# A change to a kernel

A Trainium2 kernel in raw Bass. Each change is traced through the code before it is run; then its result is given, and at the end why.

## The inputs

The reference program's inputs, by name, type and shape:

~~~text
L0_attn_x: float32 [4, 256, 256]
L0_attn_Wq: float32 [256, 256]
L0_attn_Wkv_down: float32 [64, 256]
L0_attn_Wk_up: float32 [256, 64]
L0_attn_Wv_up: float32 [256, 64]
L0_attn_Wo: float32 [256, 256]
L0_ffn_w_fc: float32 [1024, 256]
L0_ffn_w_proj: float32 [256, 1024]
~~~

## The kernel

This version passes the check below. Parts that the changes do not touch are left out, as marked.

~~~python
import concourse.bass as bass
from concourse import mybir
from contextlib import ExitStack
B, T, C, L, H, F = 4, 256, 256, 64, 16, 1024
HD = C // H
P = 128
WINDOW, SINK = 64, 4
TT_ = T // P
CC = C // P
FC = F // P
G = 4
NT = H // G
BLK = 64
LN_EPS, FFN_EPS = 1e-5, 1e-6
BIAS_ROWS = BLK + 2 * H + SINK
# ... lines 16 to 21 left out
def layer_kernel(nc, x, wq, wkv, wku, wvu, wo, wfc, wproj, c_idf, c_idb, c_mask0, c_mask1,
# ... lines 23 to 29 left out
    with ctx:
# ... lines 31 to 41 left out
        bias = sb("bias", [BIAS_ROWS, 2 * H + 1, P], bf16)
        mov = sb("mov", [BIAS_ROWS, T], bf16)
# ... lines 44 to 81 left out
        un = sb("un", [P, 2], fp32)
# ... lines 83 to 98 left out
        lat = sb("lat", [P, T], fp16)
        latS = sb("latS", [P, H, SINK], fp16)
        QH = sb("QH", [P, 2, 2, T], fp16)
        QL = sb("QL", [P, 2, 2, T], fp16)
        KH = sb("KH", [P, NT, T], fp16)
        KL = sb("KL", [P, NT, T], fp16)
        BDH = sb("BDH", [P, 2, H * SINK], fp16)
# ... lines 106 to 114 left out
        E = sb("E", [P, G, NT, T], fp32)
        ES = sb("ES", [2 * H * SINK, T], fp32)
        rden = sb("rden", [P, CC, T], fp32)
        y = sb("y", [P, CC, T], fp32)
        yhT = sb("yhT", [P, CC, T], fp16)
        ylT = sb("ylT", [P, CC, T], fp16)
# ... lines 121 to 136 left out
        aux = ctx.enter_context(nc.psum_tensor("aux", [P, 512], fp32))
        acc = ctx.enter_context(nc.psum_tensor("acc", [P, 512], fp32))
        ps_wq, ps_wkv = ring[2][:, 1, :], aux[:, T:T + CC * L]
# ... lines 140 to 149 left out
        bounds = sem("bounds"); rsqs = sem("rsqs"); roots = sem("roots"); scales = sem("scales"); undo = sem("undo")
        w_abs = [sem(f"w_abs{n}") for n in range(2)]; w_tot = sem("w_tot"); means = sem("means"); w_thr = sem("w_thr"); w_sign = [sem(f"w_sign{n}") for n in range(2)]; w_tern = sem("w_tern")
        dve_pro = sem("dve_pro")
# ... lines 153 to 162 left out
        s2 = stage("s2", 4); s2s = stage("s2s", 1); ex = stage("ex", 4); exs = stage("exs", 1)
        pv = stage("pv", CC); rden_ok = stage("rden_ok", CC); y_ok = stage("y_ok", CC)
        yh_ok = stage("yh_ok", CC); yl_ok = stage("yl_ok", CC); mm_wo = stage("mm_wo", 1)
        fc = stage("fc", TT_); gelu = stage("gelu", TT_); gT_ok = [stage(f"gT_ok{i}", 32) for i in range(TT_)]; gh_ok = stage("gh_ok", TT_); glo_ok = stage("glo_ok", TT_)
        sth_ok = stage("sth_ok", 2 * TT_); varh = stage("varh", TT_); row_h = stage("row_h", 2); a2_ok = stage("a2_ok", 1)
        pr = stage("pr", TT_); ffn_ok = stage("ffn_ok", TT_)
        fcT_ok = sem("fcT_ok"); prT_ok = sem("prT_ok"); sparks = sem("sparks"); last_xa = sem("last_xa"); mm_last = sem("mm_last"); last_ok = sem("last_ok"); last_out = sem("last_out")
        att_ok = stage("att_ok", 1); xa_ok = stage("xa_ok", 1); o_ok = stage("o_ok", 1)
        def wait(eng, st, b, k=None):
            s, per = st
            v = b * per + (per if k is None else k)
            if v > 0:
                eng.wait_ge(s, v)
        def lat_bank(f):
            return slot("lat", f)[:, 0, 0:T] if f > 1 else aux[:, 0:T]
        x_v = x.rearrange("b (i p) c -> b p i c", p=P)
        out_v = out.rearrange("b (i p) c -> b p i c", p=P)
        def projection_slots(f):
            return [("f_q", f, 0, [(q_ok, f, 1)]), ("f_k", f, 0, [(kl_ok, f, 1)]),
                    ("f_v", f, 0, [(v_ok, f, 1), (vs_ok, f, 1), (red1s, f, 1)])]
        def maxima_slot(f, r):
            return [("f_p1", f, r, [(red1, f, r + 1)])]
        def score_slots(b, rounds):
            return [("p2", b, r, [(ex, b, r + 1)]) for r in rounds]
        def fc_slot(a, i):
            return [("fc", a, i, [(gelu, a, i + 1)])]
        ORDER = [("f_tr", 0, 0, [])] + projection_slots(0)
        for r in range(4):
            ORDER += maxima_slot(0, r)
        for b in range(B):
            f, a = b + 1, b - 1
            second = [("F2", a, 0, [(ffn_ok, a, TT_)])]
            if 0 < b and f < B:
                q_slot, k_slot, v_slot = projection_slots(f)
# ... lines 197 to 203 stand in the diff
                ORDER += maxima_slot(f, 0) + maxima_slot(f, 1)
                ORDER += fc_slot(b, 0) + maxima_slot(f, 2) + maxima_slot(f, 3) + fc_slot(b, 1)
                ORDER += fc_slot(f, 0) + fc_slot(f, 1) if f == B - 1 else []
            else:
                ORDER += [("F2", b, 0, [])]
        AT = {(name, b, i): n for n, (name, b, i, _) in enumerate(ORDER)}
        def slot(name, b, i=0):
            return ring[(AT[(name, b, i)] + 2) % 3]
        block = ctx.enter_context(nc.Block())
        @block.sync
        def _(sp):
            sp.dma_start(xin[:, 0], x_v[0]).then_inc(ld_x[0], 16)
            sp.dma_start(idf[:], c_idf).then_inc(ld_id, 16)
            for w, dst, n in ((wku, wku_r, 2), (wvu, wvu_r, 3)):
                for d in range(2):
                    sp.dma_start(dst[:, :, d, :], w.rearrange("(c p) k -> p c k", p=P)).then_inc(ld_w[n], 16)
            sp.dma_start(xin[:, 1], x_v[1]).then_inc(ld_x1, 16)
            sp.dma_start(wfc_r[:], wfc.rearrange("(c p) k -> p c k", p=P)).then_inc(ld_wf, 16)
            for dst, src in ((gmask, c_gmask), (vsmask, c_vsmask), (idb, c_idb), (mask0, c_mask0),
                             (mask1, c_mask1), (msink, c_msink)):
                view = dst[:].bitcast(mybir.dt.uint16) if dst.dtype == bf16 else dst[:]
                sp.dma_start(view, src).then_inc(ld_front, 16)
            sp.dma_start(wpr_r[:], wproj.rearrange("(c p) k -> p c k", p=P)).then_inc(ld_wp, 16)
            for dst, src in ((mov, c_mov), (bias, c_bias), (vsones, c_vsones)):
                view = dst[:].bitcast(mybir.dt.uint16) if dst.dtype == bf16 else dst[:]
                sp.dma_start(view, src).then_inc(ld_const, 16)
            def rows_turned(n):
                wait(sp, mm_q, n - 3)
                wait(sp, fc, n - 3)
                for ok, src, dst in ((xh_ok, xh, xhT), (xl_ok, xl, xlT)):
                    wait(sp, ok, n - 1)
                    sp.dma_start_transpose(dst[:, n % 3].rearrange("p i c n -> p (i c) n"), flat(src)).then_inc(xT_ok[0], 16)
# ... lines 236 to 350 left out
        def _(act):
# ... lines 352 to 378 left out
            def output_weights():
                act.wait_ge(w_tr, 3)
                nc.scalar.activation(woT[:, 0], ps_wo.rearrange("p (c k) -> p c k", c=CC), ACT.Copy, scale=sc[:, 4:5]).then_inc(w_ev, 1)
            def weight_signs(n, quarter, until):
                act.wait_ge((ld_wf, ld_wp)[n], 16)
                k = FC * C // 4
                nc.scalar.activation(signs[:, n, quarter * k:until * k], flat((wfc_r, wpr_r)[n])[:, quarter * k:until * k], ACT.Sign).then_inc(w_sign[n], until - quarter)
            def weight_magnitudes(n):
                act.wait_ge(w_sign[n], 4)
                k = FC * C // N_SUM
                w = flat((wfc_r, wpr_r)[n])
                for c in range(N_SUM):
                    nc.scalar.activation(w[:, c * k:(c + 1) * k], w[:, c * k:(c + 1) * k], ACT.Abs,
                                         accum_out=wsum[:, n, c:c + 1]).then_inc(w_abs[n], 1)
            def hidden(b, i):
                wait(act, fc, b, i + 1)
                if i == 0:
                    wait(act, a1_ok, b)
                    wait(act, glo_ok, b - 2)
                    wait(act, varh, b - 2)
                nc.scalar.activation(gl[:, b % 2, i, :], flat(slot("fc", b, i)), ACT.Gelu, scale=a1[:, b % 2, i:i + 1]).then_inc(gelu[0], 1)
            def first_rows_high():
                act.wait_ge(tr_x, 1)
                nc.scalar.activation(xhT[:, 0], slot("f_tr", 0)[:, 0, :].rearrange("p (i c n) -> p i c n", i=TT_, c=CC), ACT.Copy).then_inc(xh_0, 1)
            def rows_high(n):
                wait(act, xn_ok, n)
                wait(act, xT_ok, n - 2)
                nc.scalar.activation(xh[:], xn[:], ACT.Copy).then_inc(xh_ok[0], 1)
            def hidden_high(b, i):
                wait(act, gelu, b, i + 1)
                if b == 0:
                    act.wait_ge(means, 2)
# ... lines 411 to 416 stand in the diff
            def exponentials(b, r):
                tp, gp = divmod(r, 2)
                wait(act, s2, b, r + 1)
                if r == 0:
                    wait(act, pv, b - 1)
                nc.scalar.activation(E[:, 2 * gp:2 * gp + 2, 2 * tp:2 * tp + 2, :].rearrange("p g t q -> p g (t q)"), slot("p2", b, r)[:],
                                     ACT.Exp, scale=un[:, 0:1]).then_inc(ex[0], 1)
            def latents_high(f):
                wait(act, mm_lat, f)
                wait(act, mm_v, f - 1)
                nc.scalar.activation(lat[:], lat_bank(f), ACT.Copy).then_inc(lath_ok[0], 1)
                nc.scalar.activation(latS[:], lat_bank(f)[:, 0:SINK].unsqueeze(1).to_broadcast([P, H, SINK]),
                                     ACT.Copy).then_inc(lath_ok[0], 1)
            def queries_high(f):
                wait(act, mm_q, f)
                wait(act, q_ok, f - 2)
                nc.scalar.activation(flat(QH[:, f % 2]), slot("f_q", f)[:, 0, :], ACT.Copy).then_inc(qh_ok[0], 1)
            def keys_high(f):
                wait(act, mm_k, f)
                wait(act, s2, f - 1)
                nc.scalar.activation(flat(KH), flat(slot("f_k", f)), ACT.Copy, scale=KV_SCALE).then_inc(kh_ok[0], 1)
            def values_moved(f):
                wait(act, mm_v, f)
                wait(act, pv, f - 2)
                nc.scalar.activation(V[:, f % 2].rearrange("p j m s d -> p (j m) s d")[:, :, 0:3:2, :], flat(slot("f_v", f))[:, 0:3 * C]
                                     .rearrange("p (m s d) -> p m s d", s=2, d=HD), ACT.Copy, scale=KV_SCALE).then_inc(v_ok[0], 1)
            def attended_high(b, c):
                wait(act, y_ok, b, c + 1)
                if c == 0:
                    wait(act, mm_wo, b - 1)
                nc.scalar.activation(yhT[:, c, :], y[:, c, :], ACT.Copy).then_inc(yh_ok[0], 1)
            def ffn_scaled(b, i):
                wait(act, pr, b)
                wait(act, a2_ok, b)
                if i == 0:
                    wait(act, xa_ok, b - 1)
                src = acc[:, i * C:(i + 1) * C] if b == 1 else slot("F2", b)[:, i, 0:C]
                nc.scalar.activation(ffn[:, i, :], src, ACT.Copy, scale=a2[:, i:i + 1]).then_inc(ffn_ok[0], 1)
            def attended(b):
                wait(act, mm_wo, b)
                wait(act, o_ok, b - 1)
                nc.scalar.activation(att[:], acc[:].rearrange("p (i c) -> p i c", i=TT_), ACT.Copy, scale=un[:, 1:2]).then_inc(att_ok[0], 1)
            def table_ahead(b, function):
                done = 2 * b + (function == ACT.Exp)
                if done:
                    act.wait_ge(sparks, done)
                nc.scalar.activation(spark[:, 1:2], spark[:, 0:1], function).then_inc(sparks, 1)
            down_weights()
            first_rows_high()
            query_weights()
            up_weights()
            latents_high(0)
            output_weights()
# ... lines 470 to 479 stand in the diff
            for b in range(B):
                f, a = b + 1, b - 1
                if b + 2 < B:
                    next_rows(b + 2)
# ... lines 484 to 496 stand in the diff
                    hidden_high(b, 0)
                    hidden_high(b, 1)
                if b > 1:
                    ffn_scaled(a, 0)
                    ffn_scaled(a, 1)
                exponentials(b, 2)
                exponentials(b, 3)
                if b == 1:
                    rows_high(b + 2)
                    ffn_scaled(a, 0)
# ... lines 507 to 516 stand in the diff
                    hidden(b, 0)
                    attended_high(b, 1)
                    hidden_high(b, 0)
                    hidden(b, 1)
                    hidden_high(b, 1)
                    if f == B - 1:
                        hidden(f, 0)
                        hidden(f, 1)
                    table_ahead(b, ACT.Exp)
                else:
                    attended_high(b, 0)
                    attended_high(b, 1)
        @block.vector
        def _(dve):
            pro = [0]
            def did_pro(ins):
                pro[0] += 1
                ins.then_inc(dve_pro, 1)
            def settle_pro():
                dve.wait_ge(dve_pro, pro[0])
            def squared_norms(k, part):
                dve.wait_ge(w_sqtot, k + 1)
                nc.vector.tensor_scalar(sq[:, part], acc[:, 0:10].rearrange("p (a c) -> p a c", a=5)[:, part, 0], LEAST, None, ALU.max).then_inc(bounds, 1)
            def scale_factors(k, part):
                dve.wait_ge(rsqs, k + 1)
                nc.vector.tensor_scalar(sc[:, part], rsq[:, part], NORM, None, ALU.mult).then_inc(scales, 1)
            def undo_factors():
                dve.wait_ge(roots, 2)
                did_pro(nc.vector.tensor_scalar(rr[:, 0:1], root[:, 0:1], root[:, 2:3], 1.0 / (NORM ** 2 * HD ** 0.5), ALU.mult, ALU.mult))
                did_pro(nc.vector.tensor_scalar(rr[:, 1:2], root[:, 4:5], root[:, 3:4], NORM ** -2, ALU.mult, ALU.mult))
                settle_pro()
                nc.vector.tensor_scalar(un[:], rr[:], root[:, 1:2], 1.0 / (NORM * KV_SCALE), ALU.mult, ALU.mult).then_inc(undo, 1)
# ... lines 549 to 612 left out
            def row_norm(n):
                wait(dve, rstd1, n)
                wait(dve, var1, n)
                if n:
                    dve.wait_ge(tr_x, 1)
                wait(dve, xh_ok, n - 2)
                wait(dve, xl_ok, n - 2)
                for i in range(TT_):
                    nc.vector.tensor_scalar(xn[:, i, :], xin[:, n % 2, i, :], mv1[:, n % 2, i, 0:1], rs1[:, i:i + 1],
                                            ALU.subtract, ALU.mult).then_inc(xn_ok[0], 1)
# ... lines 623 to 625 left out
            def rows_low(n):
                wait(dve, xn_ok, n)
                wait(dve, xh_ok, n - 1)
                wait(dve, xT_ok, n - 2)
                nc.vector.tensor_tensor(xl[:], xn[:], xh[:], ALU.subtract).then_inc(xl_ok[0], 1)
# ... lines 631 to 634 left out
            def queries(f):
                wait(dve, qh_ok, f)
                nc.vector.tensor_tensor(flat(QL[:, f % 2]), slot("f_q", f)[:, 0, :], flat(QH[:, f % 2]), ALU.subtract).then_inc(q_ok[0], 1)
            def keys_low(f):
                wait(dve, kh_ok, f)
                nc.vector.scalar_tensor_tensor(out=flat(KL), in0=flat(slot("f_k", f)), scalar=KV_SCALE,
                                               in1=flat(KH), op0=ALU.mult, op1=ALU.subtract).then_inc(kl_ok[0], 1)
            def sink_keys(f, low_half):
                st, done = (kl_ok, bdl_ok) if low_half else (kh_ok, bdh_ok)
                wait(dve, st, f)
                src = KL if low_half else KH
                for u in range(2):
                    o = (BDL if low_half else BDH)[:, u, 2 * u * SINK:]
                    o = bass.AP(o.tensor, o.offset, [o.ap[0], [SINK, 2], [NT * SINK, G], [1, SINK]])
                    nc.vector.tensor_tensor(o, src[:, 2 * u:2 * u + 2, 0:SINK].unsqueeze(2).to_broadcast([P, 2, G, SINK]),
                                            gmask[:].unsqueeze(1).unsqueeze(3).to_broadcast([P, 2, G, SINK]), ALU.mult).then_inc(done[0], 1)
# ... lines 651 to 659 left out
            def maxima(f, r):
                wait(dve, s1, f, r + 1)
                i, gp = divmod(r, 2)
                nc.vector.tensor_reduce(out=mx[:, i, 8 * gp:8 * gp + 8], in_=slot("f_p1", f, r)[:].rearrange("p a (t k) -> p (a t) k", t=NT),
# ... lines 664 to 674 left out
            def maxima_moved(b):
                wait(dve, mT, b)
                wait(dve, s2, b - 1)
                nc.vector.tensor_copy(mov[BLK:BLK + 2 * H, :], aux[BLK:BLK + 2 * H, 0:T // 2].bitcast(bf16)).then_inc(mT_ok[0], 1)
# ... lines 679 to 691 left out
            def normalised(b, c):
                wait(dve, pv, b, c + 1)
                o = (acc, aux)[c]
                nc.vector.reciprocal(rden[:, c, :], o[:, T:2 * T]).then_inc(rden_ok[0], 1)
# ... lines 696 to 699 left out
                nc.vector.tensor_tensor(y[:, c, :], o[:, 0:T], rden[:, c, :], ALU.mult).then_inc(y_ok[0], 1)
            def attended_low(b, c):
                wait(dve, yh_ok, b, c + 1)
                if c == 0:
                    wait(dve, mm_wo, b - 1)
                nc.vector.tensor_tensor(ylT[:, c, :], y[:, c, :], yhT[:, c, :], ALU.subtract).then_inc(yl_ok[0], 1)
            def last_sum(b, i):
                wait(dve, pr, b, i + 1)
                wait(dve, a2_ok, b)
                wait(dve, ld_res, b)
                wait(dve, o_ok, b - 1)
                nc.vector.scalar_tensor_tensor(out=xff[:, i, :], in0=slot("F2", b)[:, i, 0:C], scalar=a2[:, i:i + 1],
                                               in1=xres[:, i, :], op0=ALU.mult, op1=ALU.add).then_inc(last_xa, 1)
            def last_result(b, i):
                dve.wait_ge(mm_last, i + 1)
                wait(dve, st_out, b - 1)
                dve.wait_ge(last_xa, TT_)
                nc.vector.scalar_tensor_tensor(out=ob[:, i, :], in0=(aux, acc)[i][:, 0:C], scalar=un[:, 1:2],
                                               in1=xff[:, i, :], op0=ALU.mult, op1=ALU.add).then_inc(last_ok, 1)
            row_stats(0)
            squared_norms(0, UPPER)
            row_norm(0)
            scale_factors(0, UPPER)
            row_stats(1)
            squared_norms(1, LOWER)
            down_weights_low()
            first_rows_low()
            scale_factors(1, LOWER)
            query_weights_low()
            key_weights_low()
            latents_low(0)
# ... lines 731 to 736 stand in the diff
            maxima(0, 0)
            sink_values(0)
            sink_row_maxima(0)
            maxima(0, 1)
# ... lines 741 to 747 stand in the diff
                if f == B:
                    hidden_low(a, 0)
# ... lines 750 to 759 stand in the diff
                    latents_low(1)
                    queries(1)
                    row_norm(2)
                elif b == 1:
                    second_ternary(0)
                    latents_low(2)
                    queries(2)
                    second_ternary(1)
                    second_centred()
                    hidden_low(0, 0)
                    hidden_low(0, 1)
                    row_stats(3)
                elif b == 2:
                    hidden_low(1, 0)
                    latents_low(3)
                    queries(3)
                    hidden_low(1, 1)
                    hidden_stats(1, 0)
                    hidden_stats(1, 1)
                if f < B:
                    sink_keys(f, False)
                    keys_low(f)
                    sink_keys(f, True)
                    if b == 0:
                        rows_low(2)
                    if b == 1:
                        row_norm(3)
                        hidden_stats(0, 0)
                        hidden_stats(0, 1)
                        rows_low(3)
                    normalised(b, 0)
# ... lines 791 to 816 left out
        def _(pe):
# ... lines 818 to 820 left out
            def take(name, b, i=0):
                n = taken[0]
                taken[0] += 1
                assert ORDER[n][:3] == (name, b, i), (ORDER[n][:3], name, b, i)
                if n >= 3:
                    for st, at, k in ORDER[n - 3][3]:
                        wait(pe, st, at, k)
                    if n == 3:
                        pe.wait_ge(xl_0, 1)
                    if n == 4:
                        pe.wait_ge(w_lo, N_LO)
                return ring[(n + 2) % 3]
# ... lines 833 to 836 left out
            def weights_in():
# ... lines 838 to 843 left out
                for c in range(CC):
                    last = nc.tensor.transpose(ps_wkv[:, c * L:(c + 1) * L], wkv_r[:, c * P:(c + 1) * P], idf[0:L, 0:L])
                last.then_inc(w_tr, 1)
                weight_norms(0, UPPER)
                for n, (w, dst) in enumerate(((wku_r, ps_wku), (wvu_r, ps_wvu))):
                    pe.wait_ge(ld_w[2 + n], 32)
                    for h in range(CC):
                        last = nc.tensor.transpose(dst[:, h * P:(h + 1) * P], w[:, h].rearrange("p d l -> p (d l)"), idf[:])
                last.then_inc(w_tr, 1)
            def output_weights_in():
                pe.wait_ge(ld_w[4], 16)
                for c in range(CC):
                    for h in range(CC):
                        last = nc.tensor.transpose(ps_wo[:, c * C + h * P:c * C + (h + 1) * P], wo_r[:, h, c * P:(c + 1) * P], idf[:])
                last.then_inc(w_tr, 1)
# ... lines 859 to 869 left out
            def transposed_rows():
                s = take("f_tr", 0)
                for i in range(TT_):
                    wait(pe, xn_ok, 0, i + 1)
                    for c in range(CC):
                        last = nc.tensor.transpose(s[:, 0, i * C + c * P:i * C + (c + 1) * P], xn[:, i, c * P:(c + 1) * P], idf[:])
                last.then_inc(tr_x, 1)
            def latents(f):
# ... lines 878 to 884 left out
                o = take("lat", f)[:, 0, 0:T] if f > 1 else aux[:, 0:T]
                for n, (x_half, w_half) in enumerate(HALVES):
                    for c in range(CC):
                        last = nc.tensor.matmul(o.rearrange("p (i n) -> p i n", i=TT_), wkvT[:, w_half, c].rearrange("p d l -> p (d l)"), (xhT, xlT)[x_half][:, f % 3, :, c, :],
                                                start=(n == 0 and c == 0), stop=(n == 2 and c == CC - 1))
                last.then_inc(mm_lat[0], 1)
            def q_products(f):
                if f == 0:
                    pe.wait_ge(w_ev, 2)
                s = take("f_q", f)
                for u in range(2):
                    for n, (x_half, w_half) in enumerate(((0, 0), (1, 0), (0, 1))):
                        if f == 0 and u == 0 and w_half:
                            pe.wait_ge(w_lo, 3)
                        for c in range(CC):
                            last = nc.tensor.matmul(s[:, 0, u * T:(u + 1) * T].rearrange("p (i n) -> p i n", i=TT_),
                                                    wqT[:, w_half, c, u * P:(u + 1) * P], (xhT, xlT)[x_half][:, f % 3, :, c, :],
                                                    start=(n == 0 and c == 0), stop=(n == 2 and c == CC - 1), skip_group_check=True)
                last.then_inc(mm_q[0], 1)
            def k_products(f):
# ... lines 905 to 909 left out
                s = take("f_k", f)
                for t in range(NT):
                    if f == 0 and t == 2:
                        pe.wait_ge(w_lo, N_V)
                    for w_half in range(2):
                        last = nc.tensor.matmul(s[:, t // 2, (t % 2) * T:(t % 2 + 1) * T],
                                                wkT[:, w_half, t % 2, t // 2 * G:t // 2 * G + G].rearrange("p g e d -> p (g e d)"), lat[:],
                                                start=(w_half == 0), stop=(w_half == 1), skip_group_check=True)
                last.then_inc(mm_k[0], 1)
            def v_products(f):
                s = take("f_v", f)
                for j in range(3):
                    for w_half in range(2):
                        last = nc.tensor.matmul(s[:, j // 2, (j % 2) * C:(j % 2 + 1) * C], lat[:, BLK * j:BLK * j + P],
                                                wvT[:, w_half], start=(w_half == 0), stop=(w_half == 1), skip_group_check=True)
                for w_half in range(2):
                    for d in range(2):
                        nc.tensor.matmul(s[BLK * d:BLK * d + BLK, 1, C:C + P], latS[:].rearrange("p h s -> p (h s)"), wvT[:, w_half, d * P:(d + 1) * P],
                                         start=(w_half == 0), stop=(w_half == 1), skip_group_check=True)
                sink_maxima(f, s[:, 1, 512 - TT_ * H * SINK:512]).then_inc(mm_v[0], 1)
            def sink_maxima(f, o):
# ... lines 931 to 934 left out
                nc.tensor.matmul(o[:, 0:H * SINK], idb[:], msink[:], start=True, stop=False, skip_group_check=True)
                for i in range(TT_):
                    for u in range(2):
                        last = nc.tensor.matmul(o[:, i * H * SINK:(i + 1) * H * SINK], QH[:, f % 2, u, i * P:(i + 1) * P], BDH[:, u, :],
                                                start=False, stop=(u == 1), skip_group_check=True)
                return last
            def window_maxima(f, r):
# ... lines 942 to 944 left out
                s = take("f_p1", f, r)
                i, gp = divmod(r, 2)
                for a in range(2):
                    nc.tensor.matmul(s[:, a, :].rearrange("p (t k) -> p t k", t=NT), idb[:],
                                     (mask0, mask1)[i][:].unsqueeze(1).to_broadcast([P, NT, P]), start=True, stop=False, skip_group_check=True)
                for t in range(NT):
                    for q0, n, k0 in (((0, P, 0),), ((P, BLK, BLK), (P + BLK, BLK, P)))[i]:
                        for a in range(2):
                            g = 32 * (2 * gp + a)
                            last = nc.tensor.matmul(s[q0 % P:q0 % P + n, a, P * t:P * t + P], QH[g:g + 32, f % 2, t // 2, q0:q0 + n], KH[g:g + 32, t, k0:k0 + P],
                                                    start=False, stop=True, skip_group_check=True)
                last.then_inc(s1[0], 1)
            def window_maxima_paired(f, i):
                pair = (take("f_p1", f, 2 * i), take("f_p1", f, 2 * i + 1))
                for s in pair:
                    for a in range(2):
                        nc.tensor.matmul(s[:, a, :].rearrange("p (t k) -> p t k", t=NT), idb[:],
                                         (mask0, mask1)[i][:].unsqueeze(1).to_broadcast([P, NT, P]), start=True, stop=False, skip_group_check=True)
                for t in range(NT):
                    for q0, n, k0 in (((0, P, 0),), ((P, BLK, BLK), (P + BLK, BLK, P)))[i]:
                        for g in range(G):
                            last = nc.tensor.matmul(pair[g // 2][q0 % P:q0 % P + n, g % 2, P * t:P * t + P], QH[32 * g:32 * g + 32, f % 2, t // 2, q0:q0 + n],
                                                    KH[32 * g:32 * g + 32, t, k0:k0 + P], start=False, stop=True, skip_group_check=True)
                last.then_inc(s1[0], 2)
            def fc_tile(b, i):
                pe.wait_ge(fcT_ok, 16)
                s = take("fc", b, i)
                for n in range(2):
                    for m, (c, src) in enumerate([(c, src) for src in (xhT, xlT) for c in range(CC)]):
                        last = nc.tensor.matmul(s[:, n, :].rearrange("p (k n) -> p k n", n=P), src[:, b % 3, i, c, :], fcT[:, 4 * n:4 * n + 4, c, :],
                                                start=(m == 0), stop=(m == 2 * CC - 1))
                last.then_inc(fc[0], 1)
            def maxima_transposed(b):
                wait(pe, m_ok, b)
                wait(pe, y_ok, b - 1)
                if b == 0:
                    wait(pe, latl_ok, 0)
                for i in range(TT_):
                    last = nc.tensor.transpose(aux[BLK:BLK + 2 * H, 0:T // 2].bitcast(bf16)[:, i * P:(i + 1) * P],
                                               mhl[:, i].rearrange("p a h -> p (a h)"), idb[:])
                last.then_inc(mT[0], 1)
            def sink_scores(b):
                wait(pe, mT_ok, b)
                wait(pe, q_ok, b)
                wait(pe, bdl_ok, b)
                if b == 0:
                    pe.wait_ge(ld_const, N_CONST)
                n = H * SINK
                for d in range(2):
                    nc.tensor.matmul(aux[d * n:(d + 1) * n, 0:T], bias[:, 2 * H, 0:n], mov[:], start=True, stop=False, skip_group_check=True)
                for u in range(2):
                    for K, q in ((BDH, QH), (BDH, QL), (BDL, QH)):
                        for d in range(2):
# ... lines 998 to 1022 stand in the diff
                    for j in range(2):
                        for a in range(2):
                            hm = NT * (2 * gp + a) + 2 * tp + j
                            nc.tensor.matmul(s[:, a, T * j:T * j + BLK], bias[:, hm, :], mov[:, 0:BLK],
                                             start=(j == 0), stop=False, skip_group_check=True)
                            nc.tensor.matmul(s[:, a, T * j + BLK:T * j + T], bias[:, H + hm, :], mov[:, BLK:T],
                                             start=False, stop=False, skip_group_check=True)
                for j in range(2):
                    t = 2 * tp + j
                    for q0, n, k0 in ((0, P, 0), (P, BLK, BLK), (P + BLK, BLK, P)):
                        for K, q in ((KH, QH), (KH, QL), (KL, QH)):
                            for g in range(G):
                                last = nc.tensor.matmul(pair[g // 2][:, g % 2, T * j + q0:T * j + q0 + n], K[32 * g:32 * g + 32, t, k0:k0 + P],
                                                        q[32 * g:32 * g + 32, b % 2, t // 2, q0:q0 + n], start=False, stop=True, skip_group_check=True)
                last.then_inc(s2[0], 2)
            def second_product(b, i, o):
                wait(pe, gT_ok[i], b)
                pe.wait_ge(prT_ok, 16)
                if b == 1 and i == 0:
                    wait(pe, att_ok, b)
                for k in range(FC):
                    for src in (ghT, gloT):
                        last = nc.tensor.matmul(o.rearrange("p (c n) -> p c n", n=P), src[:, i, k, :], prT[:, :, k, :],
                                                start=((i == 0 or b != 1) and k == 0 and src is ghT),
                                                stop=(k == FC - 1 and src is gloT), skip_group_check=True)
                last.then_inc(pr[0], 1)
            def values(b, c):
                n = H * SINK
                wait(pe, ex, b, 2 * c + 2)
                if c == 0:
                    wait(pe, vs_ok, b)
                    wait(pe, v_ok, b)
# ... lines 1055 to 1060 left out
                    for part, w in enumerate((vs, vsones)):
                        for d, o in enumerate((acc, aux)):
                            nc.tensor.matmul(o[:, part * T:(part + 1) * T], w[d * n:(d + 1) * n].rearrange("p h d -> p (h d)"), ES[d * n:(d + 1) * n],
                                             start=(part == 0), stop=False, skip_group_check=True)
                for s in range(2):
                    for q0, m, j in ((0, P, 0), (P, BLK, 1), (P + BLK, BLK, 2)):
                        for part in range(2):
                            for k in range(4):
                                t, g = 2 * c + s, k
                                w = pair_ones[:, s:s + 2, :] if part else V[:, b % 2, j, 4 * c + k, s:s + 2, :]
                                last = nc.tensor.matmul((acc, aux)[c][32 * k:32 * k + 32, part * T + q0:part * T + q0 + m], w.rearrange("p a d -> p (a d)"),
                                                        E[:, g, t, q0:q0 + m], start=False, stop=True, skip_group_check=True)
                last.then_inc(pv[0], 1)
            def output_product(b):
                wait(pe, yh_ok, b)
                wait(pe, yl_ok, b)
                for j in range(TT_):
                    for n, (y_half, w_half) in enumerate(HALVES):
                        for c in range(CC):
                            last = nc.tensor.matmul(acc[:, j * C:(j + 1) * C], (yhT, ylT)[y_half][:, c, j * P:(j + 1) * P], woT[:, w_half, c, :],
                                                    start=(n == 0 and c == 0), stop=(n == 2 and c == CC - 1), skip_group_check=True)
                last.then_inc(mm_wo[0], 1)
            def last_output_product(b):
                for c in range(CC):
                    wait(pe, yh_ok, b, c + 1)
                    wait(pe, yl_ok, b, c + 1)
                    if c == 0:
                        wait(pe, y_ok, b)
                    for j, o in enumerate((aux, acc)):
                        for n, (y_half, w_half) in enumerate(HALVES):
                            last = nc.tensor.matmul(o[:, 0:C], (yhT, ylT)[y_half][:, c, j * P:(j + 1) * P], woT[:, w_half, c, :],
                                                    start=(n == 0 and c == 0), stop=(n == 2 and c == CC - 1), skip_group_check=True)
                        if c == CC - 1:
                            last.then_inc(mm_last, 1)
            kept_busy(8, ring[0][:, 0, :])
            weights_in()
            transposed_rows()
            weight_norms(1, LOWER)
            output_weights_in()
            kept_busy(2, ring[0][:, 0, :])
            latents(0)
            q_products(0)
            k_products(0)
            v_products(0)
            for r in range(4):
                window_maxima(0, r)
                kept_busy(2, aux)
            weight_totals(0)
            kept_busy(4, aux)
            for b in range(B):
                f, a = b + 1, b - 1
                maxima_transposed(b)
                if 0 < b and f < B:
                    latents(f)
# ... lines 1115 to 1126 stand in the diff
                    if f < B:
                        k_products(f)
                    if b == 2:
                        second_product(1, 0, acc[:, 0:C])
                        second_product(1, 1, acc[:, C:2 * C])
                    if f == B:
                        bank = take("F2", a)
                        for i in range(TT_):
                            second_product(a, i, bank[:, i, 0:C])
                    window_scores_paired(b, 1)
                if f < B:
                    values(b, 0)
                    if b == 1:
                        bank = take("F2", 0)
                        for i in range(TT_):
                            second_product(0, i, bank[:, i, 0:C])
                    v_products(f)
                    window_maxima_paired(f, 0)
                    values(b, 1)
                    fc_tile(b, 0)
                    window_maxima_paired(f, 1)
                    fc_tile(b, 1)
                    if f == B - 1:
                        fc_tile(f, 0)
                        fc_tile(f, 1)
                    output_product(b)
                else:
                    values(b, 0)
                    values(b, 1)
                    last_bank = take("F2", b)
                    for i in range(TT_):
                        second_product(b, i, last_bank[:, i, 0:C])
                    last_output_product(b)
def shape_constants():
# ... lines 1161 to 1166 left out
    q, j = np.arange(T)[:, None], np.arange(T)[None, :]
# ... lines 1168 to 1170 left out
    p, n = np.arange(P)[:, None] % BLK, np.arange(P)[None, :]
    k["c_mask1"] = bf16_bits(np.where((n > p) & (n <= p + BLK), 0.0, MASKED))
    sink = np.where(np.arange(SINK)[None, :] <= q - WINDOW, 0.0, MASKED)
    k["c_msink"] = bf16_bits(np.tile(sink[0:P], (1, H)))
    bias = np.zeros((BIAS_ROWS, 2 * H + 1, P), np.float32)
    for hm in range(H):
        bias[0:BLK, hm] = mask[0:BLK, 0:P]
        bias[0:BLK, H + hm] = mask[BLK:P, 0:P]
        for n in (hm, H + hm):
            bias[BLK + hm, n] = bias[BLK + H + hm, n] = 1.0
        bias[BLK + hm, 2 * H, hm * SINK:(hm + 1) * SINK] = 1.0
        bias[BLK + H + hm, 2 * H, hm * SINK:(hm + 1) * SINK] = 1.0
        for s in range(SINK):
            bias[BLK + 2 * H + s, 2 * H, hm * SINK + s] = MASKED
    k["c_bias"] = bf16_bits(bias)
    mov = np.zeros((BIAS_ROWS, T), np.float32)
    mov[0:BLK] = np.tile(np.eye(BLK), (1, T // BLK))
    mov[BLK + 2 * H:] = (sink != 0).T
    k["c_mov"] = bf16_bits(mov)
    p = np.arange(P)
    k["c_gmask"] = (p[:, None] // 32 == np.arange(G)[None, :]).astype(np.float32)
    hm = np.arange(H * SINK) // SINK
    own = (8 * (hm % NT // 2) + 2 * (hm // NT) + hm % 2)[:, None] == np.arange(H)[None, :]
# ... lines 1194 to 1198 left out
def kernel(**inputs):
# ... lines 1200 to 1208 left out
    args.append(nc.dram_tensor("out_0", (B, T, C), mybir.dt.float32, kind="ExternalOutput").ap())
# ... lines 1210 to 1212 left out
~~~

## The check

Each version is built for the chip and then run in the instruction-level simulator with its race detector on. The run must end, and the outputs must be finite and agree with the reference within bounds. A version can fail by a data race, a semaphore race, a deadlock, NaN or inf, wrong values, a read of memory that it has not written, or a refusal by the build. The simulator fills memory that was never written with NaN and refuses most reads of bytes that still belong to an earlier tile. The race detector takes semaphore waits and drains, with what follows from them, as order. Queue order serves between TensorE's matmuls and transposes, except in the row-tile case below; on another engine it does not order a compute instruction's write after an earlier compute instruction's read, whatever the distance. It also counts as data races, when nothing orders them, two engines on one PSUM bank and 32-partition quadrant, reads included; two matmuls from different row tiles of one tiling mode into one bank and quadrant; and two Pool instructions in which different Q7 cores both read or both write the same 16 partitions, the cores being counted from each operand's start partition. A wait on an engine's compute instruction covers its earlier compute instructions. Most reads of SBUF or PSUM bytes last written under another tensor's name are refused, padding included.

## Change 1, to the kernel above

~~~diff
--- before.py
+++ after.py
@@ -197,7 +197,8 @@
                 ORDER += [("lat", f, 0, [(latl_ok, f, 2)]), q_slot] + score_slots(b, (0, 1)) + [k_slot] + score_slots(b, (2, 3))
                 ORDER += (second if b == 1 else []) + [v_slot]
             elif b == 0:
-                ORDER += score_slots(b, range(4)) + projection_slots(f)
+                q_slot, *other_slots = projection_slots(f)
+                ORDER += score_slots(b, (0, 1)) + [q_slot] + score_slots(b, (2, 3)) + other_slots
             else:
                 ORDER += score_slots(b, (0, 1)) + second + score_slots(b, (2, 3))
             if f < B:
@@ -411,6 +412,8 @@
                 wait(act, gT_ok[i], b - 1)
                 nc.scalar.activation(gh[:, i, :], gl[:, b % 2, i, :], ACT.Copy, scale=gam_r[:, 0:1]).then_inc(gh_ok[0], 1)
             def sink_exponentials(b):
+                if b == 0:
+                    act.wait_ge(undo, 1)
                 wait(act, s2s, b)
                 wait(act, pv, b - 1)
                 nc.scalar.activation(ES[:], aux[:, 0:T], ACT.Exp, scale=un[:, 0:1]).then_inc(exs[0], 1)
@@ -470,10 +473,10 @@
             queries_high(0)
             weight_signs(0, 0, 1)
             keys_high(0)
+            rows_high(1)
             weight_signs(0, 1, 2)
-            weight_signs(0, 2, 3)
             values_moved(0)
-            weight_signs(0, 3, 4)
+            weight_signs(0, 2, 4)
             weight_magnitudes(0)
             weight_signs(1, 0, 4)
             weight_magnitudes(1)
@@ -484,13 +487,15 @@
                 if 0 < b and f < B:
                     latents_high(f)
                     queries_high(f)
-                if b == 0:
-                    rows_high(1)
-                else:
+                if b:
                     attended(a)
                 sink_exponentials(b)
                 exponentials(b, 0)
+                if b == 0:
+                    latents_high(1)
                 exponentials(b, 1)
+                if b == 0:
+                    queries_high(1)
                 if 0 < b and f < B:
                     keys_high(f)
                 if f == B:
@@ -507,10 +512,8 @@
                     ffn_scaled(a, 1)
                 if f < B:
                     if b == 0:
-                        latents_high(1)
-                        queries_high(1)
+                        keys_high(1)
                         rows_high(2)
-                        keys_high(1)
                     values_moved(f)
                     table_ahead(b, ACT.Gelu)
                     attended_high(b, 0)
@@ -731,6 +734,7 @@
             value_weights_low()
             output_weights_low()
             queries(0)
+            row_norm(1)
             dve.wait_ge(ld_front, N_FRONT)
             sink_keys(0, False)
             keys_low(0)
@@ -741,7 +745,7 @@
             maxima(0, 2)
             maxima(0, 3)
             row_maxima(0)
-            sink_keys(0, True)
+            rows_low(1)
             dve.wait_ge(ld_const, N_CONST)
             for b in range(B):
                 f, a = b + 1, b - 1
@@ -750,10 +754,9 @@
                     hidden_low(a, 1)
                 maxima_moved(b)
                 if b == 0:
+                    sink_keys(0, True)
                     undo_factors()
-                    row_norm(1)
                     weight_means(0)
-                    rows_low(1)
                     first_ternary()
                     weight_means(1)
                     row_stats(2)
@@ -998,25 +1001,6 @@
                             last = nc.tensor.matmul(aux[d * n:(d + 1) * n, 0:T], K[:, u, :], q[:, b % 2, u, :], start=False,
                                                     stop=(u == 1 and K is BDL), skip_group_check=True)
                 last.then_inc(s2s[0], 1)
-            def window_scores(b, r):
-                tp, gp = divmod(r, 2)
-                s = take("p2", b, r)
-                for j in range(2):
-                    for a in range(2):
-                        hm = NT * (2 * gp + a) + 2 * tp + j
-                        nc.tensor.matmul(s[:, a, T * j:T * j + BLK], bias[:, hm, :], mov[:, 0:BLK],
-                                         start=(j == 0), stop=False, skip_group_check=True)
-                        nc.tensor.matmul(s[:, a, T * j + BLK:T * j + T], bias[:, H + hm, :], mov[:, BLK:T],
-                                         start=False, stop=False, skip_group_check=True)
-                for j in range(2):
-                    t = 2 * tp + j
-                    for q0, n, k0 in ((0, P, 0), (P, BLK, BLK), (P + BLK, BLK, P)):
-                        for K, q in ((KH, QH), (KH, QL), (KL, QH)):
-                            for a in range(2):
-                                g = 32 * (2 * gp + a)
-                                last = nc.tensor.matmul(s[:, a, T * j + q0:T * j + q0 + n], K[g:g + 32, t, k0:k0 + P],
-                                                        q[g:g + 32, b % 2, t // 2, q0:q0 + n], start=False, stop=True, skip_group_check=True)
-                last.then_inc(s2[0], 1)
             def window_scores_paired(b, tp):
                 pair = (take("p2", b, 2 * tp), take("p2", b, 2 * tp + 1))
                 for gp, s in enumerate(pair):
@@ -1115,12 +1099,11 @@
                     q_products(f)
                 sink_scores(b)
                 if b == 0:
-                    window_scores(b, 0)
+                    window_scores_paired(0, 0)
                     weight_totals(1)
-                    for r in range(1, 4):
-                        window_scores(b, r)
                     latents(1)
                     q_products(1)
+                    window_scores_paired(0, 1)
                     k_products(1)
                 else:
                     window_scores_paired(b, 0)
~~~

### Trace

1. Hunks in order.
 - ORDER at b == 0 becomes p2 0, p2 1, f_q 1, p2 2, p2 3, f_k 1, f_v 1. It touches the three `ring` slots and their release waits.
 - `sink_exponentials` gains `act.wait_ge(undo, 1)` at b == 0, guarding `un`.
 - ACT prologue: `rows_high(1)` moves in after `keys_high(0)`, and `weight_signs(0, 2, 4)` merges two quarters.
 - ACT loop, b == 0: `latents_high(1)` follows exponentials 0, `queries_high(1)` follows exponentials 1, and `keys_high(1)` now precedes `rows_high(2)`.
 - DVE: `row_norm(1)` moves after `queries(0)`, `rows_low(1)` after `row_maxima(0)`, and `sink_keys(0, True)` after `maxima_moved(0)`.
 - PE: `window_scores` is deleted. At b == 0 the order is paired(0,0), weight_totals(1), latents(1), q_products(1), paired(0,1), k_products(1).

2. Does `take` agree with ORDER? Indices: f_tr 0, f_q/f_k/f_v 1 to 3, f_p1 4 to 7, p2 0 at 8, p2 1 at 9, f_q1 at 10, p2 2 at 11, p2 3 at 12, f_k1 at 13, f_v1 at 14, f_p1 of f=1 at 15 and 16, fc at 17. PE takes p2 0 and 1, then nothing for `latents(1)` (f is not above 1, so `aux`), then f_q1, p2 2, p2 3 and f_k1; f_v1 comes after `values(0, 0)`. Every `assert ORDER[n][:3]` holds. Ring slots for n = 8 to 14 are 1, 2, 0, 1, 2, 0, 1, and `slot()` uses the same formula.

3. Release waits, from `ORDER[n - 3]`: n=8, 9, 10 wait for red1 of rounds 1, 2, 3 (values 2, 3, 4). n=11 waits ex 1, n=12 ex 2, n=13 q_ok(1), n=14 ex 3, n=15 ex 4, n=16 kl_ok(1). Each slot's last listed reader is released before reuse.

4. Does ACT against PE deadlock? ACT at b == 0 runs sink exp, ex 0, latents_high(1), ex 1, queries_high(1), ex 2, ex 3, keys_high(1). paired(0,0) does `last.then_inc(s2[0], 2)`, so ex 0 and ex 1 both have s2. latents_high(1) needs mm_lat(1), which PE issues before any wait on ex. queries_high(1) needs mm_q(1); f_q1 waits only on DVE maxima. paired(0,1) needs ex 2 in count, that is exponentials 0 and 1, which precede queries_high(1). No cycle here.

5. The DVE side of that: f_k1 waits q_ok(1), from `queries(1)`, which follows `weight_means(1)` and `latents_low(1)`. Weight total 1 comes from PE after paired(0,0), before f_k1; lath_ok comes from latents_high(1). Both lie upstream. keys_high(1) then gets mm_k(1) and `wait(act, s2, f - 1)`, value 4. `row_norm(2)` precedes `sink_keys(1, False)`, and rows_high(2) now runs after keys_high(1); `rows_low(2)` comes later on DVE than `keys_low(1)`. The chain runs forward.

6. Can moving `sink_keys(0, True)` starve PE? PE `sink_scores(0)` waits mT_ok and bdl_ok. DVE `maxima_moved(0)` needs mT, which `maxima_transposed(0)` gives from m_ok and latl_ok. PE then waits while DVE runs sink_keys, whose only printed wait is kl_ok(0). That frees PE.

7. Is `un` written before the first Exp? Formerly ACT's `rows_high(1)` waited for xn_ok(1), which came after `undo_factors`. That cover has gone. The new `act.wait_ge(undo, 1)` replaces it directly, and `undo_factors` needs nothing from the sink exponentials in its printed lines; `roots` is raised in lines left out.

8. Early `row_norm(1)`: it writes `xn`, which PE's transposes read; `dve.wait_ge(tr_x, 1)` orders that. `xh_ok` and `xl_ok` at n-2 = -1 ask for nothing, and `xh` and `xl` have no earlier printed use. It waits rstd1(1) and var1(1); `row_stats(1)` is earlier on DVE, while the writer of rs1 is in lines left out. `rows_high(1)` then needs xn_ok(1), after `queries(0)`, whose qh_ok(0) comes from `queries_high(0)`, earlier on ACT. values_moved(0) is behind rows_high(1), and PE's n=6 waits v_ok(0), but nothing before row_norm(1) needs n=6.

9. `rows_low(1)` waits xh_ok(0), the first rows_high. SP's `rows_turned(1)` waits those same counts, so xhT and xlT slot 1 no longer depend on anything inside the loop. `row_norm(2)` still waits xh_ok(0) and xl_ok(0) before overwriting xn.

10. `weight_signs(0, 2, 4)` covers 2k to 4k and raises `until - quarter` = 2, so w_sign[0] totals 1+1+2 = 4, what `weight_magnitudes` asks.

11. Are paired scores legal at b == 0? g = 0 to 3 maps to `pair[g // 2][:, g % 2]`, four distinct banks, so two row tiles never share a bank. K, q and mov are covered: `sink_scores` waits mT_ok, q_ok and ld_const, and n=5 waited kl_ok(0). Round r = 2*tp + gp matches `divmod(r, 2)` in exponentials.

12. Does `latents(1)` overwrite `aux[:, 0:T]` while ACT reads it in `ES[:], aux[:, 0:T]`? The old path had cover: window_scores(0,3) took n=11, waiting ex 1, and that ACT instruction follows the sink exponential. Now only n=8 and n=9 precede latents(1), with red1 waits, so this cover is lost. The Trainium skill's PSUM page makes PE writing and ScalarE reading one bank and quadrant a collision. An explicit wait on `exs` could sit in `latents`' left-out lines. They certainly hold the function's other waits (rows and weights), but neither presence nor absence of this one is shown. The place stays open.

13. Later users of `aux` and `acc`: `values(0, 0)` writes both. PE has by then passed n=13, q_ok(1), and DVE's `queries(1)` follows `latents_low(1)` and `weight_means(1)`, so those reads are done. ACT's read in latents_high(1) precedes lath_ok, which latents_low(1) needs.

14. Other reuse: `lat` is rewritten after mm_v(0) through `wait(act, mm_v, f - 1)`. QH and QL use index 1 while scores of b=0 use index 0. KH is rewritten after s2 reaches 4, and KL only after kh_ok(1). BDL and BDH of f=1 are rewritten after kh_ok(1), which comes through s2 = 4 and so covers PE's sink scores.

15. Weighing: slot order, release waits, cycles and `un` all close on printed lines. The riskiest new access is latents(1) into `aux`, whose deciding line is not printed; a data race there is the one ranked alternative. No printed line shows a fault, and the lost cover on `un`, closed by `act.wait_ge(undo, 1)`, is repaired explicitly. The forecast is a pass, with a data race on `aux` as the main risk.

Verdict before the run: it passes the check (chance of passing: 68 in 100).

### Result

The version passed the check. It also gave the right result on a Trainium2 chip.

## Why change 1 passed

A near version failed with a data race:

~~~text
RaceCondition: Single-core race (core 0)
READ(un) without proper synchronization with prior op WRITE(un) which is DVE instruction #46, but this READ is only synchronized with DVE instructions through #43.
Prior Instruction I-624 : DVE TensorScalarPtr wait:S[dve_pro]>=2 out=[dt.float32@un_set:[[2, 128], [1, 2]]] in=[dt.float32@rr_set:[[2, 128], [1, 2]], dt.float32@root_set+1:[[5, 128], [1, 1]], 0.25] op0=AluOpType.mult reverse0=False op1=AluOpType.mult reverse1=False apply_transpose=False is_tensor_scalar_addr=False is_scalar_tensor_tensor=False is_tensor_tensor_scan=False negate_second_output=False  update:S[undo]++1
[cut]
~~~

From that version to this one:

~~~diff
--- before.py
+++ after.py
@@ -413,4 +413,6 @@
                 nc.scalar.activation(gh[:, i, :], gl[:, b % 2, i, :], ACT.Copy, scale=gam_r[:, 0:1]).then_inc(gh_ok[0], 1)
             def sink_exponentials(b):
+                if b == 0:
+                    act.wait_ge(undo, 1)
                 wait(act, s2s, b)
                 wait(act, pv, b - 1)
~~~

Most exposed is the first read of `un`, in `nc.scalar.activation(ES[:], aux[:, 0:T], ACT.Exp, scale=un[:, 0:1])`. Before the change, ACT ran `rows_high(1)` first; its `wait(act, xn_ok, n)` was met by `row_norm(1)`, which stood after `undo_factors()` on DVE. A wait on an engine's compute instruction covers its earlier compute instructions, by the check's own rule, so `un` was covered by accident. The change moves `row_norm(1)` ahead of the loop, and that cover goes.

What remains is `s2s`, reached through PE's `wait(pe, bdl_ok, b)`. That covers DVE only up to `sink_keys(0, True)`, which stands before `undo_factors()`. The near version's message fits: the WRITE(un) is DVE #46, with `update:S[undo]++1`, while the read is ordered only through #43. `undo_factors` issues three instructions, so #43 is likely the second `sink_keys` instruction. The reader is cut from the message; it is likely the sink exponential.

`act.wait_ge(undo, 1)` waits on the write itself. Later ACT reads of `un` follow that wait. The overview page of the Trainium skill gives the rule: engines run in parallel and synchronize only through semaphores. The near version on a chip: not run.

The trace in hindsight. The forecast was right. Step 7 decided it: it names the lost `xn_ok` cover on `un` and the wait that replaces it. Step 15 ranked `latents(1)` into `aux` as the riskiest access, but the near run broke at `un`. Step 12 rested on the left-out lines of `latents`; the pass settles that the simulator saw no race there, not which line orders it. Steps 7 and 8 also leaned on left-out lines, for `roots` and for the writer of `rs1`; the run ended without a hang or a race at either. The recounted indices, slots and release waits of steps 2 and 3 agree with the code.

To carry over. When a producer such as `row_norm(1)` is moved earlier, list what its semaphore covered by accident on that engine, here the write of `un`, and check that each such reader is still covered, by a wait of its own or by one that it follows.
